# A change to a kernel

A Trainium2 kernel in Tile. Each change is traced through the code before it is run; then its result is given, and at the end why.

## The inputs

The reference program's inputs, by name, type and shape:

~~~text
L0_attn_x: float32 [4, 1024, 256]
L0_attn_wq: float32 [256, 256]
L0_attn_w_down: float32 [256, 128]
L0_attn_wk_up: float32 [128, 256]
L0_attn_wv_up: float32 [128, 256]
L0_attn_wo: float32 [256, 256]
L0_ffn_q_nw: float32 [255, 256]
L0_ffn_q_nb: float32 [255]
L0_ffn_q_w1: float32 [256, 256, 16]
L0_ffn_q_b1: float32 [256, 16]
L0_ffn_q_w2: float32 [256, 16, 256]
L0_ffn_q_b2: float32 [256, 256]
L0_ffn_k_nw: float32 [255, 256]
L0_ffn_k_nb: float32 [255]
L0_ffn_k_w1: float32 [256, 256, 16]
L0_ffn_k_b1: float32 [256, 16]
L0_ffn_k_w2: float32 [256, 16, 256]
L0_ffn_k_b2: float32 [256, 256]
L0_ffn_v_nw: float32 [255, 256]
L0_ffn_v_nb: float32 [255]
L0_ffn_v_w1: float32 [256, 256, 16]
L0_ffn_v_b1: float32 [256, 16]
L0_ffn_v_w2: float32 [256, 16, 256]
L0_ffn_v_b2: float32 [256, 256]
L0_ffn_f_nw: float32 [255, 256]
L0_ffn_f_nb: float32 [255]
L0_ffn_f_w1: float32 [256, 256, 16]
L0_ffn_f_b1: float32 [256, 16]
L0_ffn_f_w2: float32 [256, 16, 256]
L0_ffn_f_b2: float32 [256, 256]
~~~

## The kernel

This version passes the check below. Parts that the changes do not touch are left out, as marked.

~~~python
# ... lines 1 to 3 stand in the diff
import numpy as np
import concourse.bacc as bacc
import concourse.bass as bass
import concourse.tile as tile
from concourse import mybir
from concourse._compat import with_exitstack
from concourse.bass_utils import run_bass_kernel_spmd
from concourse.bass_types import dram_disjoint_views
from concourse.masks import make_identity, make_upper_triangular
F32 = mybir.dt.float32
BF16 = mybir.dt.bfloat16
I32 = mybir.dt.int32
# ... lines 16 to 18 left out
PSUM = bass.MemoryType.PSUM
DRAM = bass.MemoryType.DRAM
P = 128
B, T, E = 4, 1024, 256
NTOK = B * T
NT = NTOK // P
TPB = T // P
KC = E // P
# ... lines 27 to 29 left out
LW = 16
EPB = P // LW
NBLK = LEAVES // EPB
TOP = 5
SUB = EPB - 1
W1W = P + EPB
B2G = 4
B2R = 3 * B2G * EPB
B2S = E // B2G
B2W = NBLK * B2S + E - B2S
B2P = B2G * (EPB * B2W + B2S)
NGRP = (NTOK - NBLK) // P + NBLK
GCOL = 64
NSLOT = NGRP * P
FFFS = ("q", "k", "v", "f")
GT = 4
GTOK = GT * P
H = 16
HD = E // H
HPAD = 32
# ... lines 50 to 54 left out
def bc(ap, axis, n):
    v = ap.unsqueeze(axis)
    shape = list(v.shape)
    shape[axis] = n
    return v.to_broadcast(shape)
@with_exitstack
def macaron_kernel(ctx: ExitStack, tc: tile.TileContext, a: dict, out: bass.AP):
    nc = tc.nc
    const = ctx.enter_context(tc.tile_pool(name="const", bufs=1))
    dram = ctx.enter_context(tc.tile_pool(name="dram", bufs=1, space=DRAM))
    psum = {}
    @contextmanager
    def banks(pairs, singles, few=0):
        with ExitStack() as es:
            for key, bufs in (("two", pairs), ("big", singles), ("sm", few)):
                if bufs:
                    psum[key] = es.enter_context(
                        tc.tile_pool(name=f"p{key}", bufs=bufs, space=PSUM, reuse_waits="tile")
# ... lines 73 to 88 left out
    held = ctx.enter_context(ExitStack())
    xn = None
    def hold_rows():
        nonlocal xn
        pool = held.enter_context(
            tc.tile_pool(name="rows", bufs=1, side="right", reuse_waits="tile")
        )
        xn = pool.tile([P, NT, E + 1], F32, name="xn")
    def load_x(lo, n=GT):
# ... lines 98 to 104 left out
    for lo in range(0, 2 * GT, GT):
# ... lines 106 to 108 left out
        for _ in range(2 * n):
# ... lines 110 to 133 left out
    sides = const.tile([P, SUB, 2], F32, name="sides")
# ... lines 135 to 140 left out
    b1p = [const.tile([3 * NBLK, W1W], BF16, name=f"b1p_{nm}") for nm in FFFS]
    below = [dram.tile([P, KC * SUB * NBLK], F32, name=f"below_{nm}") for nm in FFFS]
    b2i = [dram.tile([3, B2P], BF16, name=f"b2i_{nm}") for nm in FFFS]
    with tc.tile_pool(name="nodes", bufs=2) as np_, banks(0, 8):
        nwT = np_.tile([P, KC, len(FFFS), 2 * P], F32, name="nwT", bufs=1)
        nc.vector.memset(thr, 0.0)
        for f, nm in enumerate(FFFS):
            pt = [sm([P, 2 * P]) for _ in range(KC)]
# ... lines 149 to 196 left out
        for i in range(1, 3):
            nc.vector.scalar_tensor_tensor(
                edge[:, i : i + 1], wl[:, :1], i / 2, edge[:, :1], ALU.mult, ALU.add
            )
        part = np_.tile([P, 3, NBLK], F32, name="part", bufs=1)
        for i, by in ((0, -1.0), (1, 2.0), (2, -1.0)):
            nc.vector.tensor_scalar(
                part[:, i], row, edge[:, i : i + 1], by, ALU.is_ge, ALU.mult
            )
        nc.vector.tensor_add(part[:, 0], part[:, 0], part[:, 1])
        nc.vector.tensor_add(part[:, 0], part[:, 0], part[:, 2])
        own = np_.tile([P, 3], F32, name="own", bufs=1)
# ... lines 209 to 211 left out
        for f in range(3):
            nc.vector.scalar_tensor_tensor(
                own[:, f : f + 1], t1, float(f * NBLK), keep, ALU.is_equal, ALU.mult
            )
            nc.vector.tensor_scalar(anc[:, f], part[:, 0], own[:, f : f + 1], None, ALU.mult)
        pb = sm([P, 3, NBLK])
        nc.tensor.matmul(pb, ones[: 3 * NBLK], anc[: 3 * NBLK], start=True, stop=True)
        nc.vector.tensor_scalar(rights, pb, 0.5, TOP / 2, ALU.mult, ALU.add)
        for i in range(2):
            nc.vector.memset(sides[:, :, i], float(i))
        nc.vector.tensor_copy(t1, pid)
        for q in range(1, NBLK // B2G):
            nc.vector.tensor_scalar(
                keep, pid, float(B2G * q), -float(B2G), ALU.is_ge, ALU.mult
            )
            nc.vector.tensor_add(t1, t1, keep)
        group = np_.tile([P, 3, B2G, EPB], F32, name="group", bufs=1)
# ... lines 229 to 239 left out
    osrt = [dram.tile([NSLOT, E], F32, name=f"os_{nm}") for nm in FFFS[:3]]
    xs_f = dram.tile([NSLOT, E + 1], F32, name="xs_f")
    ytok = dram.tile([NTOK, E], F32, name="ytok")
    w1d = [dram.tile([P, KC, NBLK, W1W], F32, name=f"w1d_{nm}") for nm in FFFS]
    SPARE = (0, 48, 53, 58, NGRP)
    zero = const.tile([P, E + 1], F32, name="zero")
    nc.vector.memset(zero[:, :E], 0.0)
    nc.vector.tensor_scalar_add(zero[:, E:], pid, float(NTOK))
    nc.gpsimd.dma_start(rows_x[NTOK:], zero[:, :E])
# ... lines 249 to 256 stand in the diff
                rest[f * NBLK : (f + 1) * NBLK].rearrange("p (q c) -> p q c", c=E),
# ... lines 258 to 275 stand in the diff
            rows.rearrange("(g p) c -> p g c", p=P), bc(zero[:, :width], 1, n // P)
        )
    def rows_moments(pool, dst, src):
        st = pool.tile([P, 6], F32, name="bn_st", tag="bn_st")
        nc.vector.bn_stats(st, src)
        nc.vector.bn_aggr(dst, st)
    def both_norms(pool, var, n, tag=""):
        r = pool.tile([P, n], F32, name="ln_r", tag="ln_r" + tag)
        nc.vector.tensor_scalar_add(r, var, 1e-5)
# ... lines 285 to 287 left out
        nc.scalar.activation(s, var, AF.Sqrt, scale=E / (E - 1.0))
# ... lines 289 to 294 left out
    def transposed(pool, src, nm, bufs=None):
        pt = sm([P, KC, P])
        for c in range(KC):
            nc.tensor.transpose(pt[:, c, :], src[:, c * P : (c + 1) * P], ident)
        dst = pool.tile([P, KC, P], F32, name=nm, tag=nm, bufs=bufs)
        nc.scalar.copy(dst, pt)
# ... lines 301 to 303 left out
    def keep_rows(queue, lo, hi):
        queue.dma_start(
            rows_x[lo * P : hi * P].rearrange("(i p) e -> p i e", p=P), xn[:, lo:hi, :E]
        )
    def route(pool, fs, t, oh, acc, n=GT):
        m = len(fs) * NBLK
        xT = pool.tile([P, KC, GTOK], F32, name="xT", tag="xT")[:, :, : n * P]
        for i in range(0, n, 2):
            w = min(2, n - i)
            pt = sm([P, KC, 2 * P])
            for k in range(w):
                for c in range(KC):
                    nc.tensor.transpose(
                        pt[:, c, k * P : (k + 1) * P], x_of(t + i + k)[:, c * P : (c + 1) * P], ident
                    )
            nc.scalar.copy(xT[:, :, i * P : (i + w) * P], pt[:, :, : w * P])
# ... lines 320 to 348 left out
        live = {}
# ... lines 350 to 376 left out
    def ranks(pool, oh, acc, rows, lo, hi, first, skips=()):
# ... lines 378 to 394 left out
    def blocks_ended(pool, acc, t, found, last=True, k=0, before=()):
# ... lines 396 to 417 left out
        tiles = cst[:NBLK, C_G : C_G + GCOL]
# ... lines 419 to 426 left out
    def tile_blocks(pool, n, end, gblk, sel, own):
# ... lines 428 to 432 left out
        po = sm([B2R, GCOL])
        nc.tensor.matmul(po, fours, sel[:NBLK], start=True, stop=True)
        nc.vector.tensor_copy(own, po)
    def placement(pool, oh, acc, pieces, gblk, sel, own, inv, slot, ahead=False):
        parts = {}
        def part(nm, c, shape, dtype, bufs=2):
# ... lines 439 to 442 left out
        def low(c):
            lo, hi = pieces[c]
# ... lines 445 to 470 left out
        def high(c, first, table):
            lo, hi = pieces[c]
# ... lines 473 to 476 left out
            at = pool.tile([P, n], F32, name="at", tag="at")
# ... lines 478 to 483 left out
            tiles = pool.tile([P, n, GCOL], BF16, name="tiles", tag="row")
# ... lines 485 to 504 left out
        def rest(done=0):
# ... lines 506 to 508 left out
            first = pool.tile([P, NBLK], F32, name="first", tag="first")
# ... lines 510 to 522 left out
    RUNS = (0, NT // 2, NT - TPB, NT - GT, NT)
    def in_runs(pool, oh, acc, rows, gblk, sel, own):
        ends, full, skips = [], None, []
        ended, before = None, ()
        def small(nm, k):
            return pool.tile([P, NBLK], F32, name=f"{nm}{k}", tag=f"{nm}{k}")
        def run(k):
            nonlocal full, ended, before
            lo, hi = RUNS[k : k + 2]
            cnt = counts(pool, acc, hi)
# ... lines 533 to 539 left out
            if k:
# ... lines 541 to 543 left out
                skips.append((full, skip))
            firsts.append(first)
            ends.append(end)
# ... lines 547 to 553 left out
            for t in range(lo, hi, NT // 2):
                for _ in ranks(pool, oh, acc, rows, t, min(t + NT // 2, hi), firsts[0], skips):
                    pass
                yield
            last = k + 2 == len(RUNS)
            found = []
            yield from blocks_ended(pool, acc, hi, found, last, k, before)
# ... lines 561 to 566 left out
                nc.vector.tensor_copy(ended, n)
            if last:
                tile_blocks(pool, ended, end, gblk, sel, own)
        firsts = []
        return run
    def scatter(slot, view, t, row):
        nc.gpsimd.indirect_dma_start(
            out=view,
            out_offset=bass.IndirectOffsetOnAxis(ap=slot[:, t : t + 1], axis=0),
# ... lines 576 to 584 stand in the diff
    PART = [(hf, c) for hf in range(LEAVES // P) for c in range(KC)]
    def load_part(queue, pool, f, hf, c, bufs=2):
        raw = pool.tile([P, P, LW], F32, name=f"raw_{FFFS[f]}{hf}{c}", tag="raw", bufs=bufs)
        queue.dma_start(raw, a[f"{FFFS[f]}_w1"][hf * P : (hf + 1) * P, c * P : (c + 1) * P])
        return raw
    def load_raw(queue, pool, f, bufs=2):
        return [load_part(queue, pool, f, *p, bufs) for p in PART[:bufs]]
    def load_b1(pool, f):
        given = pool.tile([3 * NBLK, P], F32, name=f"given_{FFFS[f]}", tag="given", bufs=2)
        b1 = pool.tile([3 * NBLK, W1W], F32, name=f"b1_{FFFS[f]}", tag="b1", bufs=2)
        nb = a[f"{FFFS[f]}_nb"]
        nc.gpsimd.memset(b1[:, P + SUB :], 0.0)
        for k in range(3):
            at = slice(k * NBLK, (k + 1) * NBLK)
            nc.sync.dma_start(
                given[at], a[f"{FFFS[f]}_b1"].rearrange("(b e) l -> b (e l)", e=EPB)
# ... lines 601 to 607 left out
        kept = "k (e l) -> k l e" if f == 3 else "k (l e) -> k l e"
        nc.gpsimd.tensor_copy(
            b1[:, :P].rearrange(kept, l=LW), given.rearrange("k (e l) -> k l e", l=LW)
        )
        nc.gpsimd.tensor_copy(b1p[f], b1)
        for k in range(1, 3):
            for q in range(k, 3):
                one = slice(q * NBLK, (q + 1) * NBLK)
                nc.gpsimd.tensor_sub(b1[one], b1[one], b1p[f][one])
                nc.gpsimd.tensor_copy(b1p[f][one], b1[one])
    def load_first(queue, pool, f, w1, raws, on_both=True, bufs=2):
        nb_half = P // EPB
        sub = pool.tile([P, KC, SUB * NBLK], F32, name=f"sub_{FFFS[f]}", tag="sub")
        queue.dma_start(sub, below[f].rearrange("p (c n) -> p c n", c=KC))
        for n in (1, 2, 4):
            lo = NBLK * (n - 1)
            nc.gpsimd.tensor_copy(
                w1[:, :, :, P + n - 1 : P + 2 * n - 1],
                sub[:, :, lo : lo + NBLK * n].rearrange("p c (b j) -> p c b j", j=n),
            )
        for k, (hf, c) in enumerate(PART):
            raw = raws.pop(0)
            dst = w1[:, c, hf * nb_half : (hf + 1) * nb_half, :P].rearrange(
                "p b (e l) -> p l b e" if f == 3 else "p b (l e) -> p l b e", l=LW
            )
            for l0 in range(0, LW, 4):
                pw = sm([P, 4, P])
                for l in range(4):
                    nc.tensor.transpose(pw[:, l, :], raw[:, :, l0 + l], ident)
                src = pw.rearrange("p l (b e) -> p l b e", e=EPB)
                if l0 % 8 and on_both:
                    nc.vector.tensor_copy(dst[:, l0 : l0 + 4], src)
                else:
                    nc.scalar.copy(dst[:, l0 : l0 + 4], src)
                if l0 + 4 == LW and k + 1 + len(raws) < len(PART):
                    raws.append(load_part(queue, pool, f, *PART[k + 1 + len(raws)], bufs))
                yield
    def keep_first(f, w1, *after):
        half = NBLK // 2
        parts = [(c, slice(h, h + half)) for c in range(KC) for h in (0, half)]
        for n, (c, bs) in enumerate(parts):
            for _ in range(after[n]):
                yield
            dma = nc.scalar.dma_start(w1d[f][:, c, bs], w1[:, c, bs])
            tc.keep_in_program_order(dma)
    def load_kept(queue, f, w1):
        return queue.dma_start(
# ... lines 655 to 664 stand in the diff
            ],
            min_val=0,
            max_val=NGRP,
# ... lines 668 to 678 stand in the diff
            out=xg,
            out_offset=None,
            in_=rows_x,
# ... lines 682 to 699 stand in the diff
                nc.tensor.transpose(pa[:, c, :], xg[:, c * P : (c + 1) * P], ident)
# ... lines 701 to 732 stand in the diff
            went = pool.tile([P, SUB, 2], BF16, name="went", tag="went", bufs=2)
            nc.vector.scalar_tensor_tensor(
                went, bc(ph[:, P:], 2, 2), 0.0, sides, ALU.is_gt, ALU.is_equal
            )
            four = pool.tile([P, 2, 2], BF16, name="four", tag="four", bufs=2)
            nc.vector.tensor_tensor(four, went[:, 1:3], bc(went[:, 0], 2, 2), ALU.mult)
            mask = pool.tile([P, B2R // EPB, EPB], BF16, name="mask", tag="mask", bufs=4)
            last = mask.rearrange("p r (a b) -> p r a b", b=2)
            nc.vector.tensor_tensor(
                last,
                bc(went[:, 3:], 1, B2R // EPB),
                bc(bc(four.rearrange("p a b -> p (a b)"), 1, B2R // EPB), 3, 2),
                ALU.mult,
            )
            split = "p (e l) -> p e l" if f == 3 else "p (l e) -> p e l"
            hm = pool.tile([P, P], F32, name="hm", tag="hm", bufs=3)
            nc.vector.tensor_tensor(
                hm.rearrange("p (e l) -> p e l", l=LW),
                ph[:, :P].rearrange(split, l=LW),
                bc(mask[:, 0], 2, LW),
                ALU.mult,
            )
            if f == 3:
# ... lines 756 to 767 stand in the diff
                pt[:B2R, 1],
                mask.rearrange("p r e -> p (r e)"),
                identb,
                start=True,
# ... lines 772 to 798 stand in the diff
                    bounds_check=NTOK - 1,
                    oob_is_err=False,
# ... lines 801 to 825 stand in the diff
                b2i[f][s, : NBLK * B2W].rearrange("(p w) -> p w", p=NBLK),
            )
        return b2s
    def fetch(pool, f, t, slot, bufs=3, tag=None, to=None):
        y = to
        if to is None:
            tag = f"y_{FFFS[f] if tag is None else tag}"
            y = pool.tile([P, E], F32, name=f"y_{FFFS[f]}", tag=tag, bufs=bufs)
        nc.gpsimd.indirect_dma_start(
            out=y,
            out_offset=None,
            in_=osrt[f],
            in_offset=bass.IndirectOffsetOnAxis(ap=slot[:, t : t + 1], axis=0),
        )
        return y
    def score(pool, qT, kT, i, to=None):
# ... lines 842 to 854 left out
        pr = to or pool.tile([P, T], F32, name="pr", tag="pr")
        rs = pool.tile([P, 1], F32, name="rs", tag="rs", bufs=4)
        yield pr, rs
        nc.scalar.activation(pr, ps, AF.Exp, bias=mx, scale=1.0 / math.sqrt(E), accum_out=rs)
    def weigh(pool, vb, t, pr, rs):
        pT = pool.tile([P, TPB, P], F32, name="pT", tag="pT")
        hb = TPB // 2
        for h, copy in enumerate((nc.vector.tensor_copy, nc.scalar.copy)):
            pt = sm([P, hb, P])
            for j in range(hb):
                n0 = (h * hb + j) * P
                nc.tensor.transpose(pt[:, j, :], pr[:, n0 : n0 + P], ident)
            copy(pT[:, h * hb : (h + 1) * hb], pt)
        yield
        po = sm([P, E])
        for j in range(TPB):
            nc.tensor.matmul(po, pT[:, j, :], vb[:, j, :], start=(j == 0), stop=(j == TPB - 1))
        nc.vector.reciprocal(rs, rs)
        nc.vector.scalar_tensor_tensor(x_of(t), po, rs, x_of(t), ALU.mult, ALU.add)
    def ffn(first: bool, last: bool):
        def drain(*gens):
            for g in gens:
                for _ in g:
                    pass
        def stage(es, name, bufs, side="left"):
            return es.enter_context(
                tc.tile_pool(name=name, bufs=bufs, side=side, reuse_waits="tile")
            )
        with ExitStack() as es:
            idx = stage(es, "idx", 1)
            slot, inv, gblk, sel, own = [], [], [], [], []
            for nm in FFFS:
                slot.append(idx.tile([P, NT], I32, name=f"slot_{nm}"))
                inv.append(idx.tile([P, GCOL], I32, name=f"inv_{nm}") if nm != "f" else None)
                gblk.append(idx.tile([1, GCOL], I32, name=f"gblk_{nm}"))
                sel.append(idx.tile([3 * NBLK, GCOL], BF16, name=f"sel_{nm}"))
                own.append(idx.tile([B2R, GCOL], F32, name=f"own_{nm}"))
            def hots_of(pool, n):
                oh = pool.tile([P, NT, n * NBLK], BF16, name=f"oh{n}")
                acc = pool.tile([P, NT + 1, n * NBLK], BF16, name=f"acc{n}")
                nc.vector.memset(acc[:, 0], 0.0)
                return oh, acc
# ... lines 897 to 903 stand in the diff
                w1 = pool.tile([P, KC, NBLK, W1W], F32, name=f"w1_{FFFS[f]}", tag="w1")
                if first:
                    nc.gpsimd.memset(w1[:, :, :, P + SUB :], 0.0)
                return w1
# ... lines 908 to 920 stand in the diff
                    def placing(pool, f, **how):
                        at = slice(f * NBLK, (f + 1) * NBLK)
                        oh, acc = (h[:, :, at] for h in hot)
                        pieces = [(t, t + TPB) for t in range(0, NT, TPB)]
                        return placement(
                            pool, oh, acc, pieces, gblk[f], sel[f], own[f], inv[f], slot[f], **how
                        )
                    with ExitStack() as rt:
                        if first:
                            for t in range(2 * GT, NT, GT):
                                load_x(t)
                            b2p = stage(rt, "b2", 1)
                            split_b2(b2p)
                        pq = stage(rt, "place_q", 1)
                        hp = stage(rt, "head", 2)
# ... lines 936 to 939 left out
                        scale, shift = [None] * NT, [None] * NT
                        def both(lo, n, tag=""):
                            sc = both_norms(hp, mom[:, lo : lo + n, 1], n, tag)
                            sh = hp.tile([P, n], F32, name="ln_s", tag="ln_s" + tag)
                            nc.vector.scalar_tensor_tensor(
                                sh, mom[:, lo : lo + n, 0], -1.0, sc, ALU.mult, ALU.mult
                            )
                            scale[lo : lo + n] = [sc[:, i : i + 1] for i in range(n)]
                            shift[lo : lo + n] = [sh[:, i : i + 1] for i in range(n)]
                        w1 = w1_of(wp, 0)
                        if first:
                            build = load_first(nc.sync, raw, 0, w1, load_raw(nc.sync, raw, 0))
                        else:
                            build = iter(())
                            load_kept(nc.sync, 0, w1)
                        w2 = load_second(nc.sync, wp, 0)
                        b2s = load_b2(nc.sync, wp, 0)
                        low, rest = placing(pq, 0, ahead=True)
                        def norms(k):
# ... lines 959 to 964 left out
                            elif lo in (0, NT - TPB):
                                n = TPB if lo else NT - TPB
                                both(lo, n, f"_{n}")
                            for t in ts_:
                                if first or t % 2:
                                    nc.scalar.activation(
# ... lines 971 to 974 left out
                                        scale=scale[t],
                                    )
                                else:
                                    nc.vector.tensor_scalar(
# ... lines 979 to 981 left out
                                        scale[t],
                                        ALU.subtract,
                                        ALU.mult,
                                    )
                            keep_rows(nc.scalar, lo, lo + GT)
                            if k in (4, 6):
                                drain(low(k // 2 - 2))
                            if k >= 4:
                                drain(islice(build, 2))
                        routes(hp, (0, 1, 2), *hot, norms)
                        drain(low(2))
                        if first:
                            for f in range(len(FFFS)):
                                load_b1(b2p, f)
                        for _ in rest(3):
                            next(build, None)
# ... lines 998 to 1038 stand in the diff
                kTs = [head.tile([P, KC, T], F32, name=f"kT{n}") for n in range(2)]
                vbs = [head.tile([P, TPB, E], F32, name="vb0")]
                def value(vb, t, i):
                    fetch(None, 2, t, slot[2], to=vb[:, i, :])
                def turned(pool, f, t, dst, bufs=3, tag=None):
                    y = fetch(pool, f, t, slot[f], bufs, tag)
                    yield
                    pt = sm([P, KC, P])
                    for c in range(KC):
                        nc.tensor.transpose(pt[:, c, :], y[:, c * P : (c + 1) * P], ident)
# ... lines 1049 to 1056 stand in the diff
                            if len(live) > 2:
                                drain(live.pop(0))
                            live.append(turned(early, f, b * TPB + i, dst[b][:, :, n], 3, ""))
                            next(live[-1])
                            yield
                            yield
# ... lines 1063 to 1073 stand in the diff
            hot_f = hots_of(stage(rs, "hot_f", 1), 1)
            raws = load_raw(nc.sync, raw, 3) if first else ()
            with in_order(), qs, ExitStack() as ats, banks(2, 4):
                if first:
                    build = load_first(nc.sync, raw, 3, w1, raws)
                    kept = keep_first(3, w1, 0, 1, 1, 1)
                else:
                    build = kept = iter(())
                    load_kept(nc.sync, 3, w1)
                ap = stage(ats, "attn", 2)
                vbs.append(ap.tile([P, TPB, E], F32, name="vb1", bufs=1))
                views = dram_disjoint_views(xs_f, NT)
                sum_views = dram_disjoint_views(osrt[1], NT)
                sums = {}
                def rest_of(c):
                    lo = c * GT
                    sums[c] = raw.tile([P, GT, E], F32, name=f"sum{c}", tag="sum", bufs=4)
# ... lines 1091 to 1094 left out
                def whole(t):
                    row = sums[t // GT][:, t % GT]
                    nc.vector.scalar_tensor_tensor(
                        row, xn[:, t, :E], 0.5, row, ALU.mult, ALU.add
# ... lines 1099 to 1103 left out
                placing = in_runs(pf, *hot_f, rows_f, gblk[3], sel[3], own[3])
                paths, runs = [], {}
                plan = {}
                def at(step, where, do, *args):
                    plan.setdefault((step, where), []).append((do, args))
                def due(step, where):
                    for do, args in plan.pop((step, where), ()):
                        do(*args)
                coming_in = {}
                def begin(kinds, t):
                    b, i = divmod(t, TPB)
                    m, n = b % 2, slice(i * P, (i + 1) * P)
                    for kind in kinds:
# ... lines 1117 to 1119 left out
                        to = (qTs, kTs)[kind == "k"][m]
                        g = turned(ap, int(kind == "k"), t, to[:, :, n])
                        next(g)
                        coming_in[kind, t] = g
                def turn(kinds, t):
                    for kind in kinds:
                        drain(coming_in.pop((kind, t)))
                def place_run(k, n):
                    if k not in runs:
                        runs[k] = placing(k)
                    drain(islice(runs[k], n))
# ... lines 1131 to 1206 left out
                for s in range(NT):
                    b, i = divmod(s, TPB)
                    weights = None
                    if s > 2:
                        weights = begin_weights()
                    if s == 4:
                        drain(second)
                    due(s, 0)
                    to = rp.tile([P, T], F32, name="pr", tag="xT") if s in (2, 3) else None
                    scores = score(ap, qTs[b % 2], kTs[b % 2], i, to)
                    scored.append((s, *next(scores)))
# ... lines 1218 to 1220 left out
                    drain(scores)
                    if s == 3:
                        second = begin_weights()
                        drain(weights)
                        weights, second = second, begin_weights()
                        drain(weights)
                    elif s > 3:
                        drain(weights)
# ... lines 1229 to 1231 left out
                weights = begin_weights()
                next(before)
                drain(weights)
                place_run(2, 9)
                for t in range(NT - 2, NT) if last else ():
# ... lines 1237 to 1240 left out
                drain(before)
            def reload():
                for t in range(0, NT, GT):
                    for _ in range(2):
                        yield
                    load_x(t)
            with banks(0, 8):
                with in_order():
                    wp = stage(fs, "w2_f", 1, "right")
                    b2s = load_b2(nc.scalar, wp, 3)
                    w2 = load_second(nc.scalar, wp, 3)
                    drain(build)
                    for g in path:
                        pass
                    place_run(3, 1)
                    place_run(3, 1)
                    go(*range(RUNS[3], NT))
                    place_run(3, 9)
                    if last:
                        go_sum(*range(RUNS[3], NT))
                    rs.close()
                    lp = stage(fs, "leaves_f", 2)
# ... lines 1263 to 1275 stand in the diff
        y = pool.tile([P, GT, E], F32, name="y", tag=tag, bufs=bufs)[:, : hi - lo]
        queue.dma_start(y, ytok[lo * P : hi * P, :].rearrange("(i p) e -> p i e", p=P))
        yield
        nc.vector.scalar_tensor_tensor(
            xn[:, ts_, :E], y, 0.5, xn[:, ts_, :E], ALU.mult, ALU.add
        )
    def attention():
        QB = 4
        QN = QB * P
        MROW, PROW = HD, HD + 1
        with ExitStack() as es:
            es.enter_context(banks(0, 6, 2))
            busy(13)
            wp = es.enter_context(tc.tile_pool(name="aw", bufs=1, reuse_waits="tile"))
            ap = es.enter_context(tc.tile_pool(name="mla", bufs=2, reuse_waits="tile"))
            wq = wp.tile([P, KC, E], F32, name="wq_sb")
            nc.sync.dma_start(wq, a["wq"].rearrange("(c p) n -> p c n", p=P))
            wd = wp.tile([P, KC, LAT], F32, name="wd_sb")
            nc.sync.dma_start(wd, a["w_down"].rearrange("(c p) n -> p c n", p=P))
            wkv = wp.tile([P, 2, E], F32, name="wkv_sb")
            nc.sync.dma_start(wkv[:, 0, :], a["wk_up"])
            nc.sync.dma_start(wkv[:, 1, :], a["wv_up"])
            wo = wp.tile([P, KC, E], F32, name="wo_sb")
            nc.sync.dma_start(wo, a["wo"].rearrange("(c p) n -> p c n", p=P))
            rope = wp.tile([P, TPB, 2, HD], F32, name="rope_sb")
            nc.sync.dma_start(rope, a["rope"])
            kpad = wp.tile([P, H, HPAD], F32, name="kpad")
            qpad = wp.tile([P, H, HPAD], F32, name="qpad")
            mpads = [wp.tile([P, QB, 4, HPAD], F32, name=f"mpad{n}") for n in range(2)]
# ... lines 1305 to 1307 left out
            qhide = wp.tile([P, TPB, TPB], F32, name="qhide")
            khide = wp.tile([P, TPB, TPB], F32, name="khide")
# ... lines 1310 to 1315 left out
            for n in range(2):
                v = wp.tile([P, TPB, H, HPAD], F32, name=f"vpad{n}")
                nc.gpsimd.memset(v[:, :, :, HD + 1 :], 0.0)
                nc.gpsimd.memset(v[:, :, :, HD : HD + 1], 1.0)
                vpads.append(v)
# ... lines 1321 to 1333 left out
            def heads_out(src):
                pt = sm([P, H // 4, P])
# ... lines 1336 to 1442 left out
            def guard(b, hg, qb):
# ... lines 1444 to 1448 left out
                pt = sm([P, QB, P])
# ... lines 1450 to 1455 left out
            def weights(b, hg, qb, j, pair, pT):
# ... lines 1457 to 1485 left out
            def level(b, hg, qb, acc):
# ... lines 1487 to 1491 left out
                pt = sm([P, QB, 4, HPAD])
# ... lines 1493 to 1618 left out
            last = in_turn([finish(b, i) for i in range(TPB)], 3)
# ... lines 1620 to 1622 left out
    ffn(first=True, last=False)
    attention()
    ffn(first=False, last=True)
def _constants():
# ... lines 1627 to 1634 left out
    inv = 1.0 / 10000.0 ** (np.arange(0, HD, 2, dtype=np.float32) / HD)
# ... lines 1636 to 1657 left out
~~~

## The check

Each version is built for the chip and then run in the instruction-level simulator with its race detector on. The run must end, and the outputs must be finite and agree with the reference within bounds. A version can fail by a data race, a semaphore race, a deadlock, NaN or inf, wrong values, a read of memory that it has not written, or a refusal by the build. The simulator fills memory that was never written with NaN and refuses most reads of bytes that still belong to an earlier tile. Tile gives a tile its slot at its first write; tiles of one tag take their slots in the order in which the code first writes them, while other ready work may be reordered; a deadlock over slots is found when the kernel is built.

## Change 1, to the kernel above

~~~diff
--- before.py
+++ after.py
@@ -1,3 +1,4 @@
+from types import SimpleNamespace
 import math
 from contextlib import ExitStack, contextmanager
 from itertools import chain, islice
@@ -249,8 +250,7 @@
     def split_b2(pool):
         n = NBLK // B2G * E
         rest = pool.tile([P, n], F32, name="b2_rest")
-        part = [pool.tile([P, n], BF16, name=f"b2_part{s}") for s in range(3)]
-        none = pool.tile([P, 3 * B2P // P], BF16, name="b2_none")
+        none = pool.tile([P, 3 * B2P // P // 2], BF16, name="b2_none")
         nc.gpsimd.memset(none, 0.0)
         for f, nm in enumerate(FFFS):
             nc.scalar.dma_start(
@@ -258,18 +258,20 @@
                 a[f"{nm}_b2"].rearrange("(q p) c -> p q c", p=NBLK),
             )
             nc.gpsimd.dma_start(
-                b2i[f].rearrange("s n -> (s n)").rearrange("(p c) -> p c", p=P), none
+                b2i[f].rearrange("s n -> (s n)").rearrange("(p i c) -> p i c", p=P, i=2),
+                bc(none, 1, 2),
             )
         for s in range(3):
-            nc.gpsimd.tensor_copy(part[s], rest)
+            part = pool.tile([P, n], BF16, name=f"b2_part{s}", tag="b2_part", bufs=2)
+            nc.gpsimd.tensor_copy(part, rest)
             for f in range(len(FFFS)):
                 rows = b2i[f][s].rearrange("(r n) -> r n", r=B2G)[:, : EPB * B2W]
                 nc.gpsimd.dma_start(
                     rows.rearrange("r (e w) -> r e w", e=EPB)[:, :, :n],
-                    part[s][f * NBLK : (f + 1) * NBLK],
+                    part[f * NBLK : (f + 1) * NBLK],
                 )
             if s < 2:
-                nc.gpsimd.tensor_sub(rest, rest, part[s])
+                nc.gpsimd.tensor_sub(rest, rest, part)
     def clear(queue, rows):
         n, width = rows.shape
         return queue.dma_start(
@@ -576,9 +578,13 @@
             in_=row,
             in_offset=None,
         )
+    def fill_second(queue, w2, f):
+        return queue.dma_start(
+            w2, a[f"{FFFS[f]}_w2"].rearrange("(b e) l d -> (e l) b d", e=EPB)
+        )
     def load_second(queue, pool, f):
         w2 = pool.tile([P, NBLK, E], F32, name=f"w2_{FFFS[f]}", tag="w2")
-        dma = queue.dma_start(w2, a[f"{FFFS[f]}_w2"].rearrange("(b e) l d -> (e l) b d", e=EPB))
+        dma = fill_second(queue, w2, f)
         if f != 3:
             tc.keep_in_program_order(dma)
         return w2
@@ -655,10 +661,11 @@
             w1.rearrange("p c b w -> p (c b w)"), w1d[f].rearrange("p c b w -> p (c b w)")
         )
     PRE = 4
+    DEEP = 6
     REGS = 16
-    def tiles_used(gblk):
+    def tiles_used(count):
         _, (used,) = nc.values_load_multi_w_load_instructions(
-            gblk[:, NGRP : NGRP + 1],
+            count,
             engines=[
                 getattr(mybir.EngineType, e)
                 for e in ("PE", "DVE", "Activation", "SP", "Pool")
@@ -668,11 +675,11 @@
             skip_runtime_bounds_check_because="the blocks' tiles are at most 63",
         )
         return used
-    def spare_leaves(used, *what):
+    def spare_leaves(pool, tree, used):
         with ExitStack() as es:
             for k in range(1, len(SPARE) - 1):
                 es.enter_context(tc.If(used > SPARE[k], preferred_fallthrough_block=False))
-                for _ in leaves(*what, part=k):
+                for _ in leaves(pool, (tree, k)):
                     pass
     def gathered(xg, inv, g):
         nc.gpsimd.indirect_dma_start(
@@ -682,18 +689,18 @@
             in_offset=bass.IndirectOffsetOnAxis(ap=inv[:, g : g + 1], axis=0),
         )
         return xg
-    def leaves(
-        pool, f, w1, w2, b2s, b1p, sel, own, inv, gblk, func, places, got, rest=None, part=0
-    ):
+    def leaves(pool, *parts):
+        seq = [(tree, g) for tree, k in parts for g in range(*SPARE[k : k + 2])]
         blk, kept = {}, {}
-        lo, hi = SPARE[part : part + 2]
-        def load(g):
+        def load(n):
+            tree, g = seq[n]
+            f = tree.f
             width = E + (f == 3)
             xg = pool.tile([P, width], F32, name="xg", tag="xg", bufs=PRE + 1 + 5 * (f // 3))
             if f == 3:
                 nc.sync.dma_start(xg, xs_f[g * P : (g + 1) * P, :])
                 return xg
-            return gathered(xg, inv, g)
+            return gathered(xg, tree.inv, g)
         def turn(xg):
             pa = sm([P, KC, P])
             for c in range(KC):
@@ -701,32 +708,35 @@
             xT = pool.tile([P, KC, P], F32, name="xgT", tag="xgT", bufs=3)
             nc.scalar.copy(xT, pa)
             return xT
-        def numbers_of(g):
-            n = min(REGS, hi - g)
+        def numbers_of(n):
+            tree, g = seq[n]
+            m = sum(other is tree for other, _ in seq[n : n + REGS])
             _, vals = nc.values_load_multi_w_load_instructions(
-                gblk[:, g : g + n],
+                tree.gblk[:, g : g + m],
                 engines=[mybir.EngineType.PE],
                 min_val=0,
                 max_val=NBLK - 1,
                 skip_runtime_bounds_check_because="block numbers are limited by a minimum",
             )
-            blk.update(zip(range(g, g + n), vals))
-        def hidden(g, xg, xT):
-            if g not in blk:
-                numbers_of(g)
+            blk.update(zip(range(n, n + m), vals))
+        def hidden(n, xg, xT):
+            if n not in blk:
+                numbers_of(n)
+            tree, g = seq[n]
+            f = tree.f
             ph = sm([P, P + SUB])
             for c in range(KC):
                 nc.tensor.matmul(
                     ph,
                     xT[:, c, :],
-                    w1[:, c, bass.ds(blk[g], 1), : P + SUB],
+                    tree.w1[:, c, bass.ds(blk[n], 1), : P + SUB],
                     start=(c == 0),
                     stop=False,
                 )
             nc.tensor.matmul(
                 ph,
-                sel[:, g : g + 1].to_broadcast([3 * NBLK, P]),
-                b1p[:, : P + SUB],
+                tree.sel[:, g : g + 1].to_broadcast([3 * NBLK, P]),
+                b1p[f][:, : P + SUB],
                 start=False,
                 stop=True,
             )
@@ -756,12 +766,14 @@
                 tok = pool.tile([P, 1], I32, name="tok", tag="tok", bufs=7)
                 nc.vector.tensor_copy(tok, xg[:, E:])
                 xs = xg
-                if rest is not None:
+                if tree.rest is not None:
                     xs = pool.tile([P, E], F32, name="xs", tag="xs", bufs=6)
-                    nc.sync.dma_start(xs, rest[g * P : (g + 1) * P, :])
-                kept[g] = tok, xs
+                    nc.sync.dma_start(xs, tree.rest[g * P : (g + 1) * P, :])
+                kept[n] = tok, xs
             return hm, mask
-        def active(g, hm, mask):
+        def active(n, hm, mask):
+            tree, g = seq[n]
+            own = tree.own[:, g : g + 1]
             pt = sm([P, 2, P])
             nc.tensor.transpose(pt[:, 0], hm, ident)
             nc.tensor.matmul(
@@ -772,27 +784,30 @@
                 stop=True,
             )
             hid = pool.tile([P, P], F32, name="hid", tag="hid", bufs=3)
-            nc.scalar.activation(hid, pt[:, 0], func)
+            nc.scalar.activation(hid, pt[:, 0], AF.Gelu if tree.f == 3 else AF.Relu)
             mT = pool.tile([B2R, P], BF16, name="mT", tag="mT", bufs=3)
-            if f == 3 or g % 2:
-                nc.scalar.activation(mT, pt[:B2R, 1], AF.Copy, scale=own[:, g : g + 1])
+            if tree.f == 3 or g % 2:
+                nc.scalar.activation(mT, pt[:B2R, 1], AF.Copy, scale=own)
             else:
-                nc.vector.tensor_scalar(mT, pt[:B2R, 1], own[:, g : g + 1], None, ALU.mult)
+                nc.vector.tensor_scalar(mT, pt[:B2R, 1], own, None, ALU.mult)
             return hid, mT
-        def result(g, hid, mT):
+        def result(n, hid, mT):
+            tree, g = seq[n]
             po = sm([P, E])
-            n = blk.pop(g)
-            nc.tensor.matmul(po, hid, w2[:, bass.ds(n, 1), :], start=True, stop=False)
-            nc.tensor.matmul(po, mT, b2s[:, bass.ds(n * B2S, E)], start=False, stop=True)
+            b = blk.pop(n)
+            nc.tensor.matmul(po, hid, tree.w2[:, bass.ds(b, 1), :], start=True, stop=False)
+            nc.tensor.matmul(
+                po, mT, tree.b2s[:, bass.ds(b * B2S, E)], start=False, stop=True
+            )
             og = pool.tile([P, E], F32, name="og", tag="og", bufs=3)
-            if f == 3:
-                tok, xs = kept.pop(g)
-                if rest is None:
+            if tree.f == 3:
+                tok, xs = kept.pop(n)
+                if tree.rest is None:
                     nc.vector.tensor_tensor(og, po, xs[:, :E], ALU.add)
                 else:
                     nc.vector.scalar_tensor_tensor(og, po, 0.5, xs, ALU.mult, ALU.add)
                 nc.gpsimd.indirect_dma_start(
-                    out=places[g],
+                    out=tree.places[g],
                     out_offset=bass.IndirectOffsetOnAxis(ap=tok, axis=0),
                     in_=og,
                     in_offset=None,
@@ -801,25 +816,28 @@
                 )
             else:
                 nc.scalar.copy(og, po)
-                nc.sync.dma_start(osrt[f][g * P : (g + 1) * P, :], og)
-        turned, hms, hids = {}, {}, {}
-        for g in range(lo - PRE, hi + 6):
-            if g == lo - PRE:
-                numbers_of(lo)
-            if g + PRE < hi and g + PRE not in got:
-                got[g + PRE] = load(g + PRE)
-            if lo <= g - 6:
-                result(g - 6, *hids.pop(g - 6))
-            if lo <= g - 2 < hi:
-                hms[g - 2] = hidden(g - 2, got.pop(g - 2), turned.pop(g - 2))
-            if lo <= g < hi:
-                turned[g] = turn(got[g])
-            if lo <= g - 4 < hi:
-                hids[g - 4] = active(g - 4, *hms.pop(g - 4))
-            if g >= lo:
+                nc.sync.dma_start(osrt[tree.f][g * P : (g + 1) * P, :], og)
+        got, turned, hms, hids = {}, {}, {}, {}
+        for n in range(-PRE, len(seq) + DEEP):
+            if n == -PRE:
+                numbers_of(0)
+            if n + PRE < len(seq):
+                got[n + PRE] = load(n + PRE)
+            if 0 <= n - DEEP:
+                result(n - DEEP, *hids.pop(n - DEEP))
+            if 0 <= n - 2 < len(seq):
+                hms[n - 2] = hidden(n - 2, got.pop(n - 2), turned.pop(n - 2))
+            if 0 <= n < len(seq):
+                turned[n] = turn(got[n])
+            if 0 <= n - 4 < len(seq):
+                hids[n - 4] = active(n - 4, *hms.pop(n - 4))
+            if n >= 0:
                 yield
     def load_b2(queue, pool, f):
-        b2s = pool.tile([B2R, B2W], BF16, name=f"b2s_{FFFS[f]}", tag="b2s")
+        return fill_b2(
+            queue, pool.tile([B2R, B2W], BF16, name=f"b2s_{FFFS[f]}", tag="b2s"), f
+        )
+    def fill_b2(queue, b2s, f):
         for s in range(3):
             queue.dma_start(
                 b2s[s * NBLK : (s + 1) * NBLK],
@@ -897,7 +915,7 @@
             def with_steps(main, *sides):
                 for n, _ in enumerate(main):
                     for every, side in sides:
-                        if n % every == every - 1:
+                        if int((n + 1) / every) > int(n / every):
                             next(side, None)
                 drain(*(side for _, side in sides))
             def w1_of(pool, f):
@@ -908,13 +926,11 @@
             qs = ExitStack()
             with ExitStack() as ws, banks(0, 8):
                 wp = stage(ws, "w", 1)
-                fp = stage(ws, "first", 1)
-                def tree(lp, f, got, *weights):
-                    what = b1p[f], sel[f], own[f], inv[f], gblk[f], AF.Relu, None, got
-                    return lp, f, *weights, *what
-                def first_rows(f):
-                    rows = [fp.tile([P, E], F32, name="xf", tag="xf", bufs=3) for _ in range(3)]
-                    return {g: gathered(xf, inv[f], g) for g, xf in enumerate(rows)}
+                lp = stage(ws, "leaves", 2)
+                trees = [
+                    SimpleNamespace(f=f, sel=sel[f], own=own[f], inv=inv[f], gblk=gblk[f])
+                    for f in range(3)
+                ]
                 with ExitStack() as hs, ExitStack() as rs:
                     hot = hots_of(stage(hs, "hots", 1), 3)
                     raw = stage(hs, "raw", 1) if first else None
@@ -998,41 +1014,36 @@
                         drain(build)
                         held.close()
                     wb = stage(rs, "w_k", 1, "right")
-                    lp = stage(hs, "leaves", 2)
                     pp = stage(hs, "place", 1)
-                    got = {}
+                    trees[0].w1, trees[0].w2, trees[0].b2s = w1, w2, b2s
+                    main = leaves(lp, *((tree, 0) for tree in trees))
+                    if first:
+                        for f in range(3):
+                            tc.keep_in_program_order(clear(nc.sync, osrt[f][SPARE[1] * P :]))
+                    places = chain(*(placing(pp, f)[1]() for f in (1, 2)))
                     for f in range(2):
-                        what = tree(lp, f, got, w1, w2, b2s)
-                        used = tiles_used(gblk[f])
-                        if first:
-                            tc.keep_in_program_order(clear(nc.sync, osrt[f][SPARE[1] * P :]))
+                        steps = SPARE[1] + (0 if f else DEEP)
                         ahead = load_raw(nc.scalar, raw, f + 1) if first else ()
                         to = (wp, wb)[f == 0]
-                        held_w1, w1 = w1, w1_of(to, f + 1)
-                        b2s = load_b2(nc.scalar, to, f + 1)
-                        coming_w2 = []
+                        tree = trees[f + 1]
+                        tree.w1 = w1_of(to, f + 1)
+                        tree.b2s = load_b2(nc.scalar, to, f + 1)
                         def second(after):
                             for _ in range(after):
                                 yield
-                            coming_w2.append(load_second(nc.scalar, to, f + 1))
+                            tree.w2 = load_second(nc.scalar, to, f + 1)
                         if first:
                             drain(second(0))
                             sides = (
-                                (3, load_first(nc.scalar, raw, f + 1, w1, ahead)),
-                                (1, keep_first(f, held_w1, 14, 4, 8, 4)),
+                                (2.6 if f else 3, load_first(nc.scalar, raw, f + 1, tree.w1, ahead)),
+                                (1, keep_first(f, trees[f].w1, 14, 4, 8, 4)),
                             )
                         else:
-                            tc.keep_in_program_order(load_kept(nc.scalar, f + 1, w1))
+                            tc.keep_in_program_order(load_kept(nc.scalar, f + 1, tree.w1))
                             sides = ((1, second(10)),)
-                        with_steps(leaves(*what), (1, placing(pp, f + 1)[1]()), *sides)
-                        (w2,) = coming_w2
-                        got = first_rows(f + 1)
-                        spare_leaves(used, *what)
-                    if first:
-                        tc.keep_in_program_order(clear(nc.sync, osrt[2][SPARE[1] * P :]))
+                        with_steps(islice(main, steps), (1, islice(places, steps)), *sides)
                     tc.no_sync_barrier()
                 hold_rows()
-                lp = stage(ws, "leaves_v", 2)
                 early = stage(ws, "early", 2)
                 head = stage(qs, "qk", 1, "right")
                 qTs = [head.tile([P, KC, T], F32, name=f"qT{n}") for n in range(2)]
@@ -1049,8 +1060,6 @@
                     nc.scalar.copy(dst, pt)
                 def coming():
                     live = []
-                    for _ in range(2):
-                        yield
                     for f, b, dst in ((1, 0, kTs), (0, 0, qTs), (1, 1, kTs)):
                         for i in range(TPB):
                             n = slice(i * P, (i + 1) * P)
@@ -1063,11 +1072,20 @@
                     for g in live:
                         drain(g)
                         yield
-                what = tree(lp, 2, got, w1, w2, b2s)
-                used = tiles_used(gblk[2])
-                sides = ((1, keep_first(2, w1, 4, 4, 4, 4)),) if first else ()
-                with_steps(leaves(*what), (1, coming()), *sides)
-                spare_leaves(used, *what)
+                sides = ((1, keep_first(2, trees[2].w1, 4, 4, 4, 4)),) if first else ()
+                with_steps(main, (1, coming()), *sides)
+                most = idx.tile([1, 1], I32, name="most")
+                nc.vector.tensor_tensor(most, gblk[0][:, NGRP:], gblk[1][:, NGRP:], ALU.max)
+                nc.vector.tensor_tensor(most, most, gblk[2][:, NGRP:], ALU.max)
+                with tc.If(tiles_used(most) > SPARE[1], preferred_fallthrough_block=False):
+                    for tree in trees[::-1]:
+                        if tree.f < 2:
+                            tree.w1, tree.w2, tree.b2s = v_homes = trees[2].w1, trees[2].w2, trees[2].b2s
+                            load_kept(nc.sync, tree.f, v_homes[0])
+                            fill_second(nc.sync, v_homes[1], tree.f)
+                            fill_b2(nc.sync, v_homes[2], tree.f)
+                        spare_leaves(lp, tree, tiles_used(gblk[tree.f][:, NGRP:]))
+                    drain(coming())
             fs, rs = es.enter_context(ExitStack()), ExitStack()
             w1 = w1_of(stage(fs, "w_f", 1), 3)
             raw, pf, rp = stage(rs, "raw_f", 1), stage(rs, "place_e", 1), stage(rs, "route_f", 2)
@@ -1263,13 +1281,13 @@
                     places = dram_disjoint_views(
                         out.rearrange("b t e -> (b t) e") if last else ytok, NGRP
                     )
-                    what = (
-                        lp, 3, w1, w2, b2s, b1p[3], sel[3], own[3], None, gblk[3], AF.Gelu, places, {},
-                        osrt[1] if last else None,
-                    )
-                    used = tiles_used(gblk[3])
-                    with_steps(leaves(*what), *(() if last else ((1, reload()),)))
-                spare_leaves(used, *what)
+                    tree = SimpleNamespace(
+                        f=3, w1=w1, w2=w2, b2s=b2s, sel=sel[3], own=own[3], gblk=gblk[3],
+                        places=places, rest=osrt[1] if last else None,
+                    )
+                    used = tiles_used(gblk[3][:, NGRP:])
+                    with_steps(leaves(lp, (tree, 0)), *(() if last else ((1, reload()),)))
+                spare_leaves(lp, tree, used)
             fs.close()
     def arrive(pool, lo, hi, queue, tag="y", bufs=None):
         ts_ = slice(lo, hi)
~~~

### Trace

1. Hunks in order.
- Import of `SimpleNamespace`.
- `split_b2`: `none` is halved; the three `part` tiles become tag `b2_part` with `bufs=2`; the zero fill of `b2i` reads `bc(none, 1, 2)`.
- `fill_second` and `fill_b2` are split out of `load_second` and `load_b2`.
- `DEEP = 6`; `tiles_used` takes an AP; `spare_leaves` takes a tree.
- `leaves` runs one pipeline over `seq`, a list of (tree, g); tags `xg`, `xgT`, `went`, `hm`, `hid`, `og` are shared over trees; registers `blk` are keyed by n.
- `with_steps` accepts a fractional `every`.
- Pool `first` and `first_rows` go; `leaves` is opened on `ws` right after `w`; `leaves_v` goes.
- The q, k, v loop: one generator `main`, all three `clear` calls first, `places` chained, weights stored on `trees`.
- `coming` loses two leading yields; spare leaves move into one `tc.If` on `most`, which reloads weights and repeats `coming()`.
- Tree 3 is called in the new form.

2. `split_b2` shapes. NBLK = 32, since NGRP = 4064 // 128 + 32 = 63, which matches "at most 63". EPB = 8, B2S = 64, B2W = 2048 + 192 = 2240, B2P = 4 × (17920 + 64) = 71936. 3 × B2P / 128 = 1686, half is 843, and `(p i c)` gives 128 × 2 × 843 = 215808 = 3 × B2P. The DMA page of the Trainium skill, "DMA: Bandwidth & Descriptors", permits a repeating source; the zero step sits in dim 1, the partitions stay in dim 0, and each destination element is named once. `nc.gpsimd.memset(none, 0.0)` writes all 843 columns first.

3. `b2_part` slots. s=0 takes slot 0, s=1 slot 1, s=2 needs slot 0. Readers of part 0 are its four DMAs and `tensor_sub(rest, rest, part)`, all traced before the s=2 copy and independent of it. No cycle forms.

4. `with_steps` counts. For whole `every`, `int((n+1)/every) > int(n/every)` holds exactly when `every` divides n+1, as before. `main` yields len(seq) + DEEP = 144 + 6 = 150 times. f=0 takes 54 yields (n = 0..53), f=1 takes 48 (n = 54..101), the last call takes n = 102..149. Sum: 54 + 48 + 48 = 150.

5. `numbers_of`. `numbers_of(0)` loads g 0..15; `hidden(16)` and `hidden(32)` load 16..31 and 32..47, with m = 16 because seq[32:48] is all tree 0. `hidden(48)` starts tree 1 at g=0. Spare parts have 5 entries, m = 5, columns up to 62.

6. When does `main` first touch tree 1? `load(n + PRE)` reaches index 48 at n=44 and reads `tree.inv` = `inv[1]`. `hidden(48)` comes at n=50 and reads `gblk[1]`, `sel[1]`, `tree.w1`. `active(48)` comes at n=52 and reads `own[1]`. `result(48)` comes at n=54, in the f=1 call. In `with_steps` step n of `main` is traced before the sides of step n.

7. Is `w1` of tree 1 whole by n=50? With `first`, `load_first` yields len(PART) × 4 times. LEAVES = 256, so PART has 2 × 2 = 4 entries and 16 yields, each after its copy. With `every` 3, advance j falls at n = 3j − 1, so the sixteenth is at n=47, before 50. For tree 2, `hidden(96)` is at n=98, local step 44. With 2.6, int((n+1)/2.6) reaches 16 at n+1 = 42 (42/2.6 = 16.15), local step 41, three steps ahead of the read. Without `first`, `load_kept` is traced before the call.

8. `tree.w2`. With `first`, `drain(second(0))` sets it at once. Otherwise `second(10)` sets it on advance 11. For tree 1 that is n=10, used at 54. For tree 2 it is local step 10, used at `result(96)`, n=102. The closure runs inside the iteration that binds `to` and `tree`.

9. Slots of `wp` (`bufs=1`), reused by tree 2. The last reader of tree 0's `w1` is `hidden(47)` at n=49; of `w2` and `b2s`, `result(47)` at n=53, the 54th step. All are traced before `w1_of(to, 2)` and `load_b2`, and `keep_first(0, ...)` is drained at the end of the first call. The extra DEEP steps exist for this.

10. Release of `wb` (`w_k`, on `rs`) after n=101. Tree 1 is indices 48..95; `result(95)` is at n=101, the last step of f=1. `keep_first(1, ...)` is drained there too. No later step names tree 1's tiles; the `tc.If` rebinds them to `trees[2]`'s tiles in `wp`, which lives on `ws`.

11. Placements. `places` gets 54 advances in f=0 and 48 in f=1, 102 in all, and is never drained beyond. Tree 1's `inv` must be written within 44 advances (n = 0..43). Tree 2's `load(96)` is at n=92, after 54 + 38 = 92 advances. The number of yields in `rest` lies in lines 506 to 522, which are left out. The verdict cannot rest on that count.

12. `coming` against `osrt[1]`. The fetch of k rows is an indirect read of `osrt[1]`, whose last main write is `result(95)` at n=101. The first advance follows n=102. `osrt[0]` ended at n=53. The two removed yields are therefore not needed for main tiles.

13. Spare rows. `coming` now runs before spare leaves of trees 0 and 1. If slots exceed tile 48, the first fetch reads rows from 6144 on, written by `clear` with finite zeros when `first`, and holding finite earlier data otherwise. `drain(coming())` inside the `tc.If` refetches into the same `kTs` and `qTs`, in dependency order after the spare writes. Values of v are fetched later, in attention. The three `clear` calls cover rows disjoint from main writes (g < 48).

14. `most`. `gblk[f][:, NGRP:]` is column 63 of 64, shape [1, 1], the same column read before. Both inputs start at partition 0, are int32, and hold values at most 63; "VectorE: DVE Perf Modes" states integers are exact below 2^24. The second op reads `most` in place under Tile's ordering.

15. Reloads inside the `tc.If`. Order is trees 2, 1, 0, so v uses its own weights before they are overwritten. `load_kept(nc.sync, 1, ...)` reads `w1d[1]`, written by `keep_first(1, ...)`; `w1d[0]` by `keep_first(0, ...)`; both precede. `fill_b2` reads `b2i`, written in `split_b2`. Shapes of the three homes are equal over trees. The reload writes follow the spare readers by the tile's access history. On register values loaded inside a conditional with nested conditionals, the Trainium skill does not say.

16. Space. `leaves` now lives during routing, about 19 KiB per partition (`xg` 5, `og` 3, `xgT` 3, `hm` and `hid` 3, plus small tags give nearer 15). Savings in that phase: one `part` of 2048 × 2 bytes = 4 KiB, `none` 1686 bytes, `first` 3 KiB. Some tiles of the other pools of that phase are left out, so the total cannot be formed. PSUM stays `banks(0, 8)`.

17. Weighing. The printed lines show no certain fault. Open risks, by order met: SBUF room during routing at build time, then the unseen yield count of the placements. The riskiest visible new access is `tree.w1` of tree 2 at `hidden(96)`, closed by `2.6 if f else 3`, with `result(47)` closed by `steps = SPARE[1] + (0 if f else DEEP)`. The version is expected to pass.

Verdict before the run: it passes the check (chance of passing: 62 in 100).

### Result

The version passed the check.

## Why change 1 passed

A near version deadlocked:

~~~text
DeadlockException: Deadlock detected!
Tile w1_k_7891 (needed by I-7892, InstMemset from kernel.py::917) is waiting for a slot of tag 'w1' of pool 'w' (bufs=1); all of that tag's slots are held by w1_v_3556.
Tile b2s_k_7896 (needed by I-7897, InstDMACopy from kernel.py::835) is waiting for a slot of tag 'b2s' of pool 'w' (bufs=1); all of that tag's slots are held by b2s_v_3558.
If the tiles on a line above must be live at the same time, raise bufs= for their tag or give some of them another tag.
  line 1665, in kernel: with tile.TileContext(nc) as tc:
~~~

From that version to this one:

~~~diff
--- before.py
+++ after.py
@@ -579,7 +579,11 @@
             in_offset=None,
         )
+    def fill_second(queue, w2, f):
+        return queue.dma_start(
+            w2, a[f"{FFFS[f]}_w2"].rearrange("(b e) l d -> (e l) b d", e=EPB)
+        )
     def load_second(queue, pool, f):
         w2 = pool.tile([P, NBLK, E], F32, name=f"w2_{FFFS[f]}", tag="w2")
-        dma = queue.dma_start(w2, a[f"{FFFS[f]}_w2"].rearrange("(b e) l d -> (e l) b d", e=EPB))
+        dma = fill_second(queue, w2, f)
         if f != 3:
             tc.keep_in_program_order(dma)
@@ -831,5 +835,8 @@
                 yield
     def load_b2(queue, pool, f):
-        b2s = pool.tile([B2R, B2W], BF16, name=f"b2s_{FFFS[f]}", tag="b2s")
+        return fill_b2(
+            queue, pool.tile([B2R, B2W], BF16, name=f"b2s_{FFFS[f]}", tag="b2s"), f
+        )
+    def fill_b2(queue, b2s, f):
         for s in range(3):
             queue.dma_start(
@@ -1074,8 +1081,8 @@
                     for tree in trees[::-1]:
                         if tree.f < 2:
-                            tree.w1 = w1_of(wp, tree.f)
-                            load_kept(nc.sync, tree.f, tree.w1)
-                            tree.w2 = load_second(nc.sync, wp, tree.f)
-                            tree.b2s = load_b2(nc.sync, wp, tree.f)
+                            tree.w1, tree.w2, tree.b2s = v_homes = trees[2].w1, trees[2].w2, trees[2].b2s
+                            load_kept(nc.sync, tree.f, v_homes[0])
+                            fill_second(nc.sync, v_homes[1], tree.f)
+                            fill_b2(nc.sync, v_homes[2], tree.f)
                         spare_leaves(lp, tree, tiles_used(gblk[tree.f][:, NGRP:]))
                     drain(coming())
~~~

The most fragile place is the reload of q and k weights inside `tc.If(tiles_used(most) > SPARE[1], ...)`. Pool `w` has `bufs=1`, so tags `w1`, `w2` and `b2s` have one slot each, and v's tiles, made before the block, hold them. `trees[::-1]` runs v's spare leaves first, so those tiles are still read inside the block.

The near version asked for new tiles there: `w1_of(wp, tree.f)`, `load_second`, `load_b2`. The message gives the rule: `w1_k_7891` waits for the slot held by `w1_v_3556`, and `b2s_k_7896` for the one held by `b2s_v_3558`. The likely reason, which the message does not state, is that a tile written before the block and still read inside it is released only after the whole block, which is scheduled as one unit, while the block needs that slot to finish. The build stopped, so no program existed.

The passing version allocates nothing there: `v_homes = trees[2].w1, trees[2].w2, trees[2].b2s`, refilled by `load_kept`, `fill_second` and `fill_b2`, each ordered after the earlier readers of the same tile. The `w1_of(to, f + 1)` in the loop also reuses the slot of `w`, but outside any conditional, with `steps = SPARE[1] + (0 if f else DEEP)` tracing `result(47)` first. Whether the check's inputs take the branch is not shown.

On a chip. No chip run of this version is shown, and a pass in the simulator leaves that open.

The trace in hindsight. Steps 10 and 15 carried the outcome: they saw the block refill v's tiles in `wp`, but never asked what a new tile of a one-slot tag would do there. Step 16 is false: "about 19 KiB per partition"; the printed tags, each slot padded to 32 bytes, give 5120 + 3072 + 3072 + 1536 + 1536 + 768 + 768 + 64 + 64 = 16000 bytes, 15.6 KiB. Step 11 (yields in `rest`) rested on left-out lines, step 16 on pools with left-out tiles, and LEAVES = 256 in step 7 was an unprinted value. The pass settles SBUF room and the yield count; it does not show that the spare branch ran.

To carry over. When a change reloads data inside a `tc.If`, check each `pool.tile` call in the block against its tag's `bufs`: if every slot is held by a tile made before the block and still read inside it, the build can deadlock, whereas refilling the existing tile needs no slot.
